# A change to a kernel

A Trainium2 kernel in Tile. Each change is traced through the code before it is run; then its result is given, and at the end why.

## The inputs

From the reference program:

~~~python
kernel_name = 'mk_metaformer_d4_conv_nhwc96_8481a1'
~~~

The reference program's inputs, by name, type and shape:

~~~text
x: float32 [4, 64, 64, 96]
L0_conv_ln_gamma: float32 [96]
L0_conv_ln_beta: float32 [96]
L0_conv_W_in: float32 [96, 4896]
L0_conv_b_in: float32 [4896]
L0_conv_W_out: float32 [96, 96]
L0_conv_b_out: float32 [96]
L0_ffn_W1: float32 [384, 96]
L0_ffn_b1: float32 [384]
L0_ffn_W2: float32 [96, 384]
L0_ffn_b2: float32 [96]
L1_conv_in_proj_w: float32 [384, 96]
L1_conv_conv_w: float32 [192, 1, 3, 3]
L1_conv_conv_b: float32 [192]
L1_conv_x_proj_weight: float32 [4, 38, 192]
L1_conv_dt_projs_weight: float32 [4, 192, 6]
L1_conv_dt_projs_bias: float32 [4, 192]
L1_conv_A_logs: float32 [768, 16]
L1_conv_Ds: float32 [768]
L1_conv_out_norm_w: float32 [192]
L1_conv_out_norm_b: float32 [192]
L1_conv_out_proj_w: float32 [96, 192]
L1_ffn_W1: float32 [384, 96]
L1_ffn_b1: float32 [384]
L1_ffn_W2: float32 [96, 384]
L1_ffn_b2: float32 [96]
L2_conv_in_proj_w: float32 [384, 96]
L2_conv_conv_w: float32 [192, 1, 3, 3]
L2_conv_conv_b: float32 [192]
L2_conv_x_proj_weight: float32 [4, 38, 192]
L2_conv_dt_projs_weight: float32 [4, 192, 6]
L2_conv_dt_projs_bias: float32 [4, 192]
L2_conv_A_logs: float32 [768, 16]
L2_conv_Ds: float32 [768]
L2_conv_out_norm_w: float32 [192]
L2_conv_out_norm_b: float32 [192]
L2_conv_out_proj_w: float32 [96, 192]
L2_ffn_W1: float32 [384, 96]
L2_ffn_b1: float32 [384]
L2_ffn_W2: float32 [96, 384]
L2_ffn_b2: float32 [96]
L3_conv_in_proj_w: float32 [384, 96]
L3_conv_conv_w: float32 [192, 1, 3, 3]
L3_conv_conv_b: float32 [192]
L3_conv_x_proj_w: float32 [4, 38, 192]
L3_conv_dt_w: float32 [4, 192, 6]
L3_conv_dt_b: float32 [4, 192]
L3_conv_A_logs: float32 [768, 16]
L3_conv_Ds: float32 [768]
L3_conv_ln_g: float32 [192]
L3_conv_ln_b: float32 [192]
L3_conv_out_proj_w: float32 [96, 192]
L3_ffn_W1: float32 [384, 96]
L3_ffn_b1: float32 [384]
L3_ffn_W2: float32 [96, 384]
L3_ffn_b2: float32 [96]
~~~

## The kernel

This version passes the check below. Parts that the changes do not touch are left out, as marked.

~~~python
from contextlib import ExitStack
import numpy as np
import concourse.bass as bass
import concourse.tile as tile
from concourse import mybir
from concourse._compat import with_exitstack
from concourse.masks import make_identity
F32 = mybir.dt.float32
F16 = mybir.dt.float16
BF16 = mybir.dt.bfloat16
F8 = mybir.dt.float8e5
AF = mybir.ActivationFunctionType
ALU = mybir.AluOpType
NB = 4
HW = 64
L = HW * HW
C = 96
NS = 16
DI = 192
R = 6
HID = 4 * C
T = 1024
MM = 512
G = MM // 128
NSTRIP = L // MM
SR = MM // HW
NSEG = L // T
PAD = HW + 2
CHUNKS = (((0, 0), (64, 1)), ((64, 0), (0, 1)), ((128, 0), (128, 1)))
NB3 = 96
NC2 = 2 * NS
XPW = NB3 + 2 * R
W_IN = 0
W_OUT = W_IN + 6 * 128
W_CW = W_OUT + 2 * C
W_CB = W_CW + 9 + 6
W_DTB = W_CB + 2
W_AL = W_DTB + 6
W_DS = W_AL + 6 * NS
W_LN = W_DS + 6
W_XP = W_LN + 4
W_SSM = W_XP + 6 * XPW
LG, LQ = C // 32, NS // 4
LT = LG * LQ
L0_GATE = 2 * C
L0_OUT = L0_GATE + C
L0_BIAS = L0_OUT + C
L0_BO = L0_BIAS + 3 * LT + 2 + 3
L0_N = L0_BO + C
F_W2 = HID
F_B1 = F_W2 + 3 * C
F_B2 = F_B1 + 3
F_N = F_B2 + C
class InOrder:
    def __init__(self, tc, engine):
        self.tc, self.engine, self.last = tc, engine, None
    def __getattr__(self, name):
        f = getattr(self.engine, name)
        def call(*a, **k):
            ins = f(*a, **k).ins
            if self.last is not None:
                self.tc.add_manual_dep(
                    ins,
                    self.last,
                    mybir.DependencyInfo(mybir.DependencyClass.NoSync, mybir.DependencyReason.DATA),
                    reason="in order",
                )
            self.last = ins.name
        return call
class Chain:
    def __init__(self, gen, need=False):
        self.gen, self.need, self.done = gen, need, False
@with_exitstack
def metaformer(ctx: ExitStack, tc: tile.TileContext, x, l0_ab, l0_rest, ssm, ffn, out):
    nc = tc.nc
    pe, act, dve, pool, sp = (
        InOrder(tc, e) for e in (nc.tensor, nc.scalar, nc.vector, nc.gpsimd, nc.sync)
    )
    pools = {
        n: ctx.enter_context(tc.tile_pool(name=f"sb{n}", bufs=n)) for n in (1, 2, 3, 4, 5, 6, 13)
    }
    dram = ctx.enter_context(tc.tile_pool(name="dram", bufs=6, space=bass.MemoryType.DRAM))
    pbc = ctx.enter_context(tc.tile_pool(name="pbc", bufs=2, space=bass.MemoryType.PSUM))
    def sb(bufs, tag, shape, dtype=F32):
        return pools[bufs].tile(shape, dtype, tag=tag, name=tag)
    def const(name, shape, dtype=F32):
        return pools[1].tile(shape, dtype, name=name)
    wides = []
    def wide():
        return wides[0].tile([128, T], F32, tag="bc", name="bc")
    banks = {"free": 2, "back": 0, "pool": pbc}
    def bank(name):
        banks["free"] -= 1
        return banks["pool"].tile([128, MM], F32, tag="ps", name=name)
    def release():
        banks["back"] += 1
    def settle():
        banks["free"] += banks["back"]
        banks["back"] = 0
    def exp_and_ln():
        act.preload_act_table_set("natural_log_exp_and_others")
    def pump(chain):
        if chain is None or chain.done:
            return False
        if callable(chain.need):
            if not chain.need():
                return False
        elif chain.need and banks["free"] < 1:
            return False
        try:
            chain.need = next(chain.gen)
        except StopIteration:
            chain.done = True
        return True
    def drain(chain, others=lambda: None, until=lambda: False):
        while chain is not None and not chain.done and not until():
            if not pump(chain):
                others()
            settle()
    exp_and_ln()
    ident = const("ident", [128, 128])
    make_identity(nc, ident)
    twice = const("twice", [128, 128])
# ... lines 124 to 127 left out
    stacked = twice[:, 0:64]
# ... lines 129 to 147 left out
    for layer in range(4):
# ... lines 149 to 159 left out
    class Norm:
        def __init__(self):
            t = sb(13, "norm", [128, 3, G])
            self.v, self.r, self.nm = (t[:, i, :] for i in range(3))
        def measure(self, src, width, e):
            st = sb(5, "st", [128, G, 6])
            mv = sb(5, "mv", [128, G, 2])
# ... lines 167 to 176 left out
        def settle(self):
            act.activation(self.r, self.r, AF.Exp, scale=-0.5)
            yield
            refine(self.r, self.v)
            pool.tensor_tensor(self.nm, self.nm, self.r, ALU.mult)
    def refine(r, v):
        t = sb(5, "t", [128, G])
        pool.tensor_tensor(t, r, r, ALU.mult)
        pool.tensor_tensor(t, t, v, ALU.mult)
        pool.tensor_scalar(t, t, -0.5, 1.5, ALU.mult, ALU.add)
        pool.tensor_tensor(r, r, t, ALU.mult)
    def normalise(dst, src, width, r, nm):
        for g in range(G):
            act.activation(
                dst[:, g, 0:width],
                src[:, g, 0:width],
                AF.Identity,
                bias=nm[:, g : g + 1],
                scale=r[:, g : g + 1],
            )
    def transpose_strip(ps, src, lo, hi):
        for g in range(G):
            pe.transpose(ps[0 : hi - lo, 128 * g : 128 * g + 128], src[:, g, lo:hi], ident)
    def tokens(d, s):
        return d[s * MM : (s + 1) * MM, :].rearrange("(g p) c -> p g c", p=128)
    class Weights:
        def __init__(self, layer):
            self.layer, self.xp = layer, None
            self.w = sb(2, "w", [128, W_XP])
            sp.dma_start(out=self.w, in_=ssm[layer - 1, :, 0:W_XP])
        def derive(self):
            w = self.w
            self.decay = sb(2, "decay", [128, 6 * NS])
            act.activation(self.decay, w[:, W_AL:W_DS], AF.Exp)
            dve.tensor_scalar(self.decay, self.decay, -1.0, None, ALU.mult)
            skip = sb(2, "skip", [128, 3])
            dve.tensor_tensor(skip, w[:, W_DS : W_DS + 3], w[:, W_DS + 3 : W_DS + 6], ALU.add)
            self.skip = sb(2, "skipd", [128, 3, 64])
            for c in range(3):
                dve.tensor_scalar(self.skip[:, c, :], stacked, skip[:, c : c + 1], None, ALU.mult)
        def load_xp(self):
            if self.xp is None:
                self.xp = sb(1, "xp", [128, 6 * XPW])
                sp.dma_start(out=self.xp, in_=ssm[self.layer - 1, :, W_XP:W_SSM])
        def derive_taps(self, some):
            if 0 in some:
                self.lo = sb(1, "tap_lo", [128, 9, 128])
                self.hi = sb(1, "tap_hi", [128, 6, 128])
            for t in some:
                src, dst = (ident, self.lo[:, t, :]) if t < 9 else (twice, self.hi[:, t - 9, :])
                act.activation(dst, src, AF.Copy, scale=self.w[:, W_CW + t : W_CW + t + 1])
    weights = {}
    class Image:
        pass
    def join_orders(im, s, hold):
        yr, yc = hold["in"].pop(s)
        if s + 1 < NSTRIP:
            load_y(im, s + 1, hold)
        cols_a, part_c = hold["cols"]
        yt = sb(2, "yt", [128, G, DI])
        def join(ps, g):
            t0, r0 = 128 * g, SR * s + 2 * g
            o, hi = ps[:, g % 2, 0:128], ps[:, g % 2, 128:DI]
            pe.matmul(o, yr[:, t0 : t0 + 128], ident, start=True, stop=False)
            for r in range(2):
                v = cols_a.rearrange("p (c r) -> p r c", r=HW)[:, r0 + r, :]
                pe.matmul(o[64 * r : 64 * r + 64], v, ident, start=False, stop=True)
            yield
            pe.matmul(hi, yc[:, t0 : t0 + 128], ident[0:64, 0:64], start=True, stop=False)
            for r in range(2):
                for k in range(2):
                    p = slice(64 * k, 64 * k + 64)
                    v = part_c.rearrange("p (c r) -> p r c", r=HW)[p, r0 + r, :]
                    q = 64 * r + 32 * k
                    pe.matmul(
                        hi[q : q + 32], v, ident[p, p], start=False, stop=True, tile_position=(64 * k, q)
                    )
        for pair in range(2):
            ps = bank("y_t")[:, 0 : 2 * DI].rearrange("p (g c) -> p g c", g=2)
            yield from join(ps, 2 * pair)
            yield
            yield from join(ps, 2 * pair + 1)
            yield
            act.copy(yt[:, 2 * pair : 2 * pair + 2, :], ps)
            release()
            yield pair == 0
        yield
# ... lines 264 to 266 left out
    def mixer_out(im, layer, s, hold):
        w = weights[layer].w
        yt, norm = hold.pop(("y", s))
        zl, zh, xr = load_z(im, s)
# ... lines 271 to 293 left out
        ps = bank("out_proj")
# ... lines 295 to 308 left out
    def load_x(im, s):
        xr = sb(2, "xr", [128, G, C])
        sp.dma_start(out=xr, in_=tokens(im.x, s))
        return xr
    def load_y(im, s, hold):
        t = slice(s * MM, (s + 1) * MM)
        yr, yc = sb(3, "pad0", [128, MM]), sb(3, "pad1", [64, MM])
        sp.dma_start(out=yc, in_=im.y[2, 0:64, t])
        sp.dma_start(out=yr[0:64], in_=im.y[0, 0:64, t])
        sp.dma_start(out=yr[64:128], in_=im.y[1, 0:64, t])
        hold["in"][s] = yr, yc
    def load_z(im, s):
        t = slice(s * MM, (s + 1) * MM)
        zl, zh = sb(2, "zl", [128, MM]), sb(2, "zh", [64, MM])
        sp.dma_start(out=zl, in_=im.z[0:128, t])
        sp.dma_start(out=zh, in_=im.z[128:DI, t])
        return zl, zh, load_x(im, s)
    def measure_x(im, s, hold):
        x1 = load_x(im, s)
        yield
        yield
        norm = Norm()
        yield from norm.measure(x1, C, 1e-5)
        hold["x", s] = x1, norm
    def feed_forward(im, layer, s, hold, dst):
        w1, w2, b = ffw[layer]
        x1, norm = hold.pop(("x", s))
# ... lines 336 to 341 left out
        ps = bank("ff_xt")
# ... lines 343 to 367 left out
        ps = bank("ff_y")
# ... lines 369 to 404 left out
        ps = bank("in_xt")
# ... lines 406 to 410 left out
    def project_in(im, layer, s, hold):
        w, xt = weights[layer].w, hold["xt"]
        pads = [sb(3, f"pad{i}", [128, SR + 2, PAD]) for i in range(2)]
        before = hold["pads"].get(s - 1)
        for i, p in enumerate(pads):
# ... lines 416 to 418 left out
            if s == 0:
                pool.memset(p[0:m, 0, :], 0.0)
            if s == NSTRIP - 1:
                pool.memset(p[0:m, SR + 1, :], 0.0)
        hold["pads"][s] = pads
        inner = slice(1, 1 + HW)
        for i, p in enumerate(pads):
            yield True
            ps = bank("in_proj")
            pe.matmul(ps, w[0:C, W_IN + 128 * i : W_IN + 128 * i + 128], xt, start=True, stop=True)
            yield
            v = ps.rearrange("p (h w) -> p h w", w=HW)
            m = 128 if i == 0 else 64
            act.copy(p[0:m, 1 : 1 + SR, inner], v[0:m])
            if i == 1:
                act.copy(p[64:128, 0:SR, inner], v[64:128])
            if before is not None:
                act.copy(before[i][0:m, SR + 1, inner], v[0:m, 0, :])
                act.copy(p[0:m, 0, inner], before[i][0:m, SR, inner])
            release()
        zs = []
        for i, m in ((0, 128), (1, 64)):
            yield True
            o = W_IN + 256 + 128 * i
            ps = bank("z")
            pe.matmul(ps[0:m], w[0:C, o : o + m], xt, start=True, stop=True)
            yield
            z = sb(2, "zl" if i == 0 else "zh", [m, MM])
            act.copy(z, ps[0:m])
            release()
            zs.append(z)
        hold["z"][s] = zs
    def take_in(im, layer, s, hold):
        yield from normalise_in(im, s, hold)
        yield
        yield from project_in(im, layer, s, hold)
    def gate_z(im, s, hold):
        if s < NSTRIP:
            for z in hold["z"][s]:
                act.activation(z, z, AF.Silu)
    def store_z(im, s, hold):
        if s < NSTRIP:
            t = slice(s * MM, (s + 1) * MM)
            for z, a in zip(hold["z"].pop(s), (0, 128)):
                sp.dma_start(out=im.z[a : a + z.shape[0], t], in_=z)
    def convolve(im, layer, s, hold):
        lo, hi = hold["pads"].pop(s)
        taps = weights[layer]
        w = taps.w
        raw = []
        groups = (
            [(taps.lo[:, t, :], lo[:, t // 3 : t // 3 + SR, t % 3 : t % 3 + HW]) for t in range(9)],
            [(taps.hi[:, t, :], hi[:, 0:SR, t : t + HW]) for t in range(3)]
            + [(taps.hi[0:64, 3 + t, :], hi[0:64, 2 : 2 + SR, t : t + HW]) for t in range(3)],
        )
        for i, group in enumerate(groups):
            ps = bank("conv")
            for at, (lhs, rhs) in enumerate(group):
                pe.matmul(ps, lhs, rhs, start=at == 0, stop=at == len(group) - 1)
                yield
            v = sb(1, f"u{i}", [128, MM])
            act.copy(v, ps)
            release()
            yield i == 0
            raw.append(v)
        for i, v in enumerate(raw):
            act.activation(v, v, AF.Silu, bias=w[:, W_CB + i : W_CB + i + 1])
        gate_z(im, s + 1, hold)
        exp_and_ln()
        yield
        yield
        store_z(im, s + 1, hold)
        t = slice(s * MM, (s + 1) * MM)
        cols_a, part_c = hold["cols"]
        sp.dma_start(out=im.u[0, 0:64, t], in_=raw[0][0:64])
        sp.dma_start(out=im.u[1, 0:64, t], in_=raw[0][64:128])
        sp.dma_start(out=im.u[2, 0:64, t], in_=raw[1][0:64])
        for p, src, dst, c0, nc_ in (
            (slice(0, 128), raw[0], cols_a, 0, HW),
            (slice(0, 64), raw[1], part_c, 0, HW // 2),
            (slice(64, 128), raw[1], part_c, HW // 2, HW // 2),
        ):
            pool.tensor_copy(
                dst[p].rearrange("p (c r) -> p r c", r=HW)[:, SR * s : SR * s + SR, :],
                src[p].rearrange("p (r c) -> p r c", c=HW)[:, :, c0 : c0 + nc_],
            )
            if p.start or p.stop == 128:
                yield
        if s == NSTRIP - 1:
            yield
            sp.dma_start(out=im.u[1, 64:128, :], in_=cols_a[0:64])
            sp.dma_start(out=im.u[0, 64:128, :], in_=cols_a[64:128])
            for k in range(2):
                sp.dma_start(
                    out=im.u[2, 64:128, k * L // 2 : (k + 1) * L // 2],
                    in_=part_c[64 * k : 64 * k + 64],
                )
    def between(im, layer, dst=None):
        hold = {"in": {}, "pads": {}, "z": {}}
        new = dram.tile([L, C], F32, tag="x", name="x") if dst is None else dst
        def columns():
            return sb(1, "cols_a", [128, L]), sb(1, "part_c", [128, L // 2])
        def first():
            if layer:
                cols_a, part_c = hold["cols"] = columns()
                sp.dma_start(out=cols_a[0:64], in_=im.y[1, 64:128, :])
                sp.dma_start(out=cols_a[64:128], in_=im.y[0, 64:128, :])
# ... lines 526 to 534 left out
        done = {"y": 0, "x": 0, "end": 0}
        def joins():
            for s in range(NSTRIP):
                yield lambda: done["x"] > s - 2
                yield True
                yield from join_orders(im, s, hold)
                done["y"] += 1
        def mixers():
            for s in range(NSTRIP):
                yield lambda: done["end"] > s - 2 and (layer == 0 or done["y"] > s)
                if layer:
                    yield from mixer_out(im, layer, s, hold)
                else:
                    yield from measure_x(im, s, hold)
                done["x"] += 1
        def feeds():
            for s in range(NSTRIP):
                yield lambda: done["x"] > s
                yield from feed_forward(im, layer, s, hold, new)
                done["end"] += 1
        yield [Chain(f()) for f in (feeds, mixers, joins)[: 3 if layer else 2]]
        if dst is not None:
            return
        def second():
            if layer + 1 not in weights:
                weights[layer + 1] = Weights(layer + 1)
                for _ in range(4):
                    yield
                weights[layer + 1].derive()
                for t in range(0, 15, 3):
                    yield
                    weights[layer + 1].derive_taps(range(t, t + 3))
            im.x = new
            im.u = dram.tile([3, 128, L], F32, tag="u", name="u")
            im.z = dram.tile([DI, L], F32, tag="z", name="z")
            hold["cols"] = columns()
            hold["in"][0] = load_x(im, 0)
            yield
            yield
        yield [Chain(second())]
        done = {"in": 0, "out": 0}
        def takes():
            for s in range(NSTRIP):
                yield lambda: done["out"] > s - 3
                yield from take_in(im, layer + 1, s, hold)
                done["in"] += 1
        def convolves():
            yield lambda: done["in"] > 0
            gate_z(im, 0, hold)
            exp_and_ln()
            yield
            yield
            store_z(im, 0, hold)
            for s in range(NSTRIP):
                yield lambda: done["in"] > min(s + 1, NSTRIP - 1)
                yield True
                yield from convolve(im, layer + 1, s, hold)
                done["out"] += 1
        yield [Chain(f()) for f in (convolves, takes)]
    class Job:
        def __init__(self, rounds, rate=1.4):
            self.rounds, self.rate, self.credit = rounds, rate, 0.0
            self.chains, self.done = [], False
        def step(self):
            self.credit = min(self.credit + self.rate, 3.0)
            while self.credit >= 1 and not self.done:
                self.credit -= 1
                while not self.done and all(c.done for c in self.chains):
                    self.chains = next(self.rounds, None)
                    self.done = self.chains is None
                if self.done:
                    break
                for c in self.chains:
                    pump(c)
        def finish(self):
            while not self.done:
                self.step()
                settle()
    class Item:
        def __init__(self, im, layer, d, seg, chunk):
            self.im, self.layer, self.d, self.seg, self.chunk = im, layer, d, seg, chunk
            self.first, self.last = (seg == 0, seg == NSEG - 1) if d == 0 else (seg == NSEG - 1, seg == 0)
    class Segment:
        pass
    def load_segment(item):
        sg = Segment()
        t = slice(item.seg * T, (item.seg + 1) * T)
        sg.steps = False
        sg.us = [sb(4, "u", [128, T]) for _ in range(3)]
        for c in range(3):
            sp.dma_start(out=sg.us[c], in_=item.im.u[c, :, t])
        weights[item.layer].load_xp()
        sg.bs = sb(2, "bs", [NB3, T], BF16)
        sg.cs = dram.tile([NC2, T], F32, tag="cs", name="cs")
        return sg
    def prepare_segment(item, sg):
        xp = weights[item.layer].xp
        rows = sg.rows = sb(1, "rows", [128, T])
        for k in range(2):
            cols = slice(k * MM, (k + 1) * MM)
            ps = bank("x_proj")
            for c in range(3):
                o = (3 * item.d + c) * XPW
                pe.matmul(
                    ps[0:XPW], xp[:, o : o + XPW], sg.us[c][:, cols], start=c == 0, stop=c == 2
                )
                if c:
                    yield
            bs = sg.bs[:, cols]
            act.copy(rows[0:XPW, cols], ps[0:XPW])
            sg.steps = k == 1
            act.copy(bs[0:32], ps[0:32])
            yield
            rem = rows[64:96, cols]
            dve.tensor_tensor(rem, ps[0:32], bs[0:32], ALU.subtract)
            release()
            yield
            for p in (32, 64):
                act.copy(bs[p : p + 32], rem)
            yield k == 0
        sp.dma_start(out=sg.cs, in_=rows[NC2 : 2 * NC2])
        pool.tensor_tensor(sg.bs[64:96], rows[64:96], sg.bs[64:96], ALU.subtract)
    def prepare_chunk(item):
        w, sg = weights[item.layer].w, item.sg
        i = 3 * item.d + item.chunk
        bias = w[:, W_DTB + i : W_DTB + i + 1]
        f = w[NB3 : NB3 + 2 * R, W_IN + 128 * i : W_IN + 128 * (i + 1)]
        delta, du = sb(2, "delta", [128, T]), sb(2, "du", [128, T])
        for k in range(2):
            cols = slice(k * MM, (k + 1) * MM)
            ps = bank("dt_proj")
            pe.matmul(ps, f, sg.rows[NB3 : NB3 + 2 * R, cols], start=True, stop=True)
            yield
            act.activation(delta[:, cols], ps, AF.Identity, bias=bias)
            release()
            yield k == 0
        act.activation(delta, delta, AF.Softplus)
        exp_and_ln()
        yield
        yield
        pool.tensor_tensor(du, delta, sg.us[item.chunk], ALU.mult)
        item.delta, item.du = delta, du
    def next_segment(items):
        sg = load_segment(items[0])
        for i in items:
            i.sg = sg
        yield
        yield
        yield True
        yield from prepare_segment(items[0], sg)
    def scans(stages, jobs, pac):
        items = [
            Item(im, layer, d, seg if d == 0 else NSEG - 1 - seg, chunk)
            for im, layer in stages
            for d in range(2)
            for seg in range(NSEG)
            for chunk in range(3)
        ]
        at = lambda q: items[q] if 0 <= q < len(items) else None
        sg = load_segment(items[0])
        for i in items[:3]:
            i.sg = sg
        drain(Chain(prepare_segment(items[0], sg), True))
        drain(Chain(prepare_chunk(items[0]), True))
        tiles = [(i, n) for i in items for n in range(NS)]
        last = len(tiles) - 1
        live = {}
        carries = {}
        per = 2 * NSEG * 3
        def start(i):
            if i.first:
                carries[i.chunk] = sb(2, f"carry{i.chunk}", [128, NS])
                pool.memset(carries[i.chunk], 0.0)
            i.carry = carries[i.chunk]
        def c_rows(k):
            i, n = tiles[k]
            c = live[k, "c"] = sb(6, "c", [128, T])
            for half in range(2):
                row = NS * half + n
                sp.dma_start(
                    out=c[64 * half : 64 * half + 64],
                    in_=i.sg.cs[row : row + 1, :].to_broadcast([64, T]),
                )
        def decays(k):
            i, n = tiles[k]
            da = live[k, "da"] = sb(3, "da", [128, T])
            at = (3 * i.d + i.chunk) * NS + n
            act.activation(da, i.delta, AF.Exp, scale=weights[i.layer].decay[:, at : at + 1])
        def b_rows(k):
            i, n = tiles[k]
            b = live[k, "b"] = wide()
            for half in range(2):
                cols = slice(half * MM, (half + 1) * MM)
                pe.matmul(
                    b[:, cols], sel[:, n, :], i.sg.bs[:, cols], start=True, stop=True
                )
        def times_b(k):
            i, n = tiles[k]
            b = live[k, "b"]
            dve.tensor_tensor(b, i.du, b, ALU.mult)
        def scan(k):
            i, n = tiles[k]
            da, b = live.pop((k, "da")), live.pop((k, "b"))
            h = live[k, "h"] = sb(4, "h", [128, T])
            step = slice(None, None, -1 if i.d else 1)
            dve.tensor_tensor_scan(
                h[:, step],
                da[:, step],
                b[:, step],
                initial=i.carry[:, n : n + 1],
# ... lines 745 to 747 left out
        def carry(k):
            i, n = tiles[k]
            if not i.last:
                end = 0 if i.d else T - 1
                act.copy(i.carry[:, n : n + 1], live[k, "h"][:, end : end + 1])
        def times_c(k):
            i, n = tiles[k]
            c = live[k, "c"]
            pool.tensor_tensor(c, live[k, "h"], c, ALU.mult)
        def add_quarters(i, v, lhs, start, stop):
            for k in range(2):
                for j in range(2):
                    p = slice(64 * j, 64 * j + 64)
                    o = 64 * (j ^ k)
                    pe.matmul(
                        i.acc[o : o + 64, j * MM : (j + 1) * MM],
                        lhs[p],
                        v[p, k * MM : (k + 1) * MM],
                        start=start,
                        stop=stop,
                        tile_position=(64 * j, o),
                    )
        def accumulate(k):
            i, n = tiles[k]
            h = live.pop((k, "c"))
            if n == 0:
                i.acc = pac.tile([128, T], F32, tag="acc", name="acc")
                if i.d == 0:
                    add_quarters(i, i.sg.us[i.chunk], weights[i.layer].skip[:, i.chunk, :], True, False)
                else:
                    add_quarters(i, i.yf, stacked, True, False)
            add_quarters(i, h, stacked, False, n == NS - 1)
        def take(i):
            i.y = sb(2, "y", [128, T])
            act.copy(i.y, i.acc)
        def store(i):
            for j in range(2):
                for k in range(2):
                    o = 64 * (j ^ k)
                    t = i.seg * T + k * MM
                    sp.dma_start(
                        out=i.im.y[i.chunk, 64 * j : 64 * j + 64, t : t + MM],
                        in_=i.y[o : o + 64, j * MM : (j + 1) * MM],
                    )
        chain = segment = None
        start(items[0])
        for k in range(2):
            c_rows(k)
            b_rows(k)
        decays(0)
        working = []
        def work():
            while working and working[0].done:
                working.pop(0)
            if working:
                working[0].step()
        half = NS // 2
        for j in range(len(tiles) // 2 + 2):
            q, m = divmod(j, half)
            a, b = 2 * j, 2 * j + 1
            on = b <= last
            if on:
                item = items[q]
                nxt = at(q + 1)
                if m == 0:
                    if q % per == 0:
                        item.im.y = dram.tile([3, 128, L], F32, tag="y", name="y")
                        working += jobs[q // per]
                    if item.chunk == 2:
                        drain(segment, work, lambda: nxt.sg.steps)
                    chain = Chain(prepare_chunk(nxt), True) if nxt is not None else None
                if item.chunk == 1 and m == 2 and at(q + 2) is not None:
                    if q % per == per - 2:
                        for job in jobs[q // per][:1]:
                            while not job.done:
                                work()
                                settle()
                    segment = Chain(next_segment(items[q + 2 : q + 5]))
                if m == 4 and nxt is not None:
                    start(nxt)
                    if nxt.d == 1:
                        nxt.yf = sb(2, "y", [128, T])
                        t = slice(nxt.seg * T, (nxt.seg + 1) * T)
                        sp.dma_start(out=nxt.yf, in_=nxt.im.y[nxt.chunk, :, t])
            def beside(n):
                pump(chain)
                pump(segment)
                if n == 13:
                    drain(chain, work)
                    if item.chunk == 2:
                        drain(segment, work)
                work()
                settle()
            if on:
                decays(b)
            for k in (a - 2, b - 2):
                if 0 <= k <= last:
                    carry(k)
            if a + 2 <= last:
                decays(a + 2)
            if 0 <= b - 2 <= last:
                times_c(b - 2)
                del live[a - 2, "h"], live[b - 2, "h"]
            for k in (a - 4, b - 4):
                if 0 <= k <= last:
                    accumulate(k)
                if k + 6 <= last:
# ... lines 855 to 867 left out
            if b + 2 <= last:
                b_rows(b + 2)
            if m == 1 and q >= 1:
                take(items[q - 1])
                store(items[q - 1])
        while working:
            work()
            settle()
    def gated(images, job, pac):
        blocks = [sb(4, "u", [128, T]) for _ in range(4)] + [sb(2, "w", [128, T])]
        for i, v in enumerate(blocks):
            n = min(T, 3 * LT * 128 - i * T)
            sp.dma_start(out=v[0:C, 0:n], in_=l0_ab[:, i * T : i * T + n])
        rest = blocks[-1][:, 3 * LT * 128 - 4 * T : T]
# ... lines 882 to 884 left out
        def block(kind, i):
            b = kind * LT + i
            return blocks[b // 8][0:C, b % 8 * 128 : b % 8 * 128 + 128]
        def col(i):
            return bias[:, i : i + 1]
        b_out = bias[:, L0_BO - L0_BIAS : L0_N - L0_BIAS]
        class Strip:
            pass
        def load(im, s):
            st = Strip()
            st.im, st.s = im, s
            st.xr = sb(2, "x1", [128, G, C])
            sp.dma_start(out=st.xr, in_=tokens(im.src, s))
            return st
# ... lines 899 to 924 left out
            rows = sb(1, ("rows", "xp")[st.s % 2], [C, 2, MM])
# ... lines 926 to 962 left out
        def finish(st):
            y = sb(6, "c", [C, MM])
            dve.tensor_tensor(y, st.gate, acc[0:C], ALU.mult)
            xr = sb(2, "yt", [128, G, C])
            sp.dma_start(out=xr, in_=tokens(st.im.src, st.s))
            yield
            for g in range(G):
                pool.tensor_tensor(xr[:, g, :], xr[:, g, :], b_out, ALU.add)
            yield True
            ps = bank("l0_out")
            for g in range(G):
                pe.matmul(
                    ps[:, C * g : C * g + C],
                    y[:, 128 * g : 128 * g + 128],
                    rest[0:C, L0_OUT : L0_OUT + C],
                    start=True,
                    stop=True,
                )
            yield
            dve.tensor_tensor(
                xr, xr, ps[:, 0 : G * C].rearrange("p (g c) -> p g c", g=G), ALU.add
            )
            release()
            yield
            sp.dma_start(out=tokens(st.im.x, st.s), in_=xr)
        acc = pac.tile([128, MM], F32, tag="sum", name="sum")
# ... lines 989 to 992 left out
        def project(t):
            st, i = t["st"], t["i"]
            t["ab"] = wide()
            for kind in range(2):
                pe.matmul(
                    t["ab"][:, kind * MM : (kind + 1) * MM], block(kind, i), st.xn, start=True, stop=True
                )
        def recur(t):
            st, i, ab = t["st"], t["i"], t["ab"]
            g = i // LQ
            da = sb(3, "da", [128, T])[:, 0:MM]
            dve.scalar_tensor_tensor(da, ab[:, 0:MM], col(i), st.delta[g], ALU.add, ALU.mult)
            db = ab[:, MM:T]
            dve.scalar_tensor_tensor(db, db, col(LT + i), st.du[g], ALU.add, ALU.mult)
            h = t["h"] = sb(4, "h", [128, T])[:, 0:MM]
            dve.tensor_tensor_scan(
                h, da, db, initial=st.carry[:, i : i + 1], op0=ALU.mult, op1=ALU.add
            )
        def project_c(t):
            t["c"] = pac.tile([128, MM], F32, tag="c", name="c")
            pe.matmul(t["c"], block(2, t["i"]), t["st"].xn, start=True, stop=True)
        def times_c(t):
            st, i, h = t["st"], t["i"], t["h"]
            act.copy(st.carry[:, i : i + 1], h[:, MM - 1 : MM])
            c = sb(6, "c", [128, T])[:, 0:MM]
            act.activation(c, t["c"], AF.Identity, bias=col(2 * LT + i))
            pool.tensor_tensor(c, h, c, ALU.mult)
            t["h"] = c
        def accumulate(three):
            for t in three:
                g, q = divmod(t["i"], LQ)
                pe.matmul(
                    acc[32 * g : 32 * g + 32],
                    fold,
                    t["h"],
                    start=q == 0,
                    stop=q == LQ - 1,
                    tile_position=(0, 32 * g),
                )
        order = [LQ * g + q for q in range(LQ) for g in range(LG)]
        tiles = [(im, s, i) for im, s in strips for i in order]
        made = {}
        current, coming, carry = None, st, None
        def make(k):
# ... lines 1037 to 1040 left out
            if i == 0:
                drain(ahead, help_job)
                current = coming
                if s == 0:
                    carry = sb(2, "l0_carry", [128, LT])
                    pool.memset(carry, 0.0)
                    im.x = dram.tile([L, C], F32, tag="x", name="x")
                current.carry = carry
                ahead = None
                if k // LT + 1 < len(strips):
                    coming = load(*strips[k // LT + 1])
                    ahead = Chain(prepare(coming))
            made[k] = {"st": current, "i": i}
            project(made[k])
        def help_job():
            if job is not None and not job.done:
                job.step()
        make(0)
        for k in range(len(tiles) + 2):
            make(k + 1)
            if k < len(tiles):
                recur(made[k])
            if 0 <= k - 1 < len(tiles):
                project_c(made[k - 1])
                times_c(made[k - 1])
            if k > LG and (k - 2) % LG == LG - 1:
                three = [made.pop(j) for j in range(k - 1 - LG, k - 1)]
                accumulate(three)
                if three[-1]["i"] == LT - 1:
                    drain(ending, help_job)
                    ending = Chain(finish(three[-1]["st"]))
            for c in (ending, ahead, ahead, ahead):
                if c is not None:
                    pump(c)
            if k >= NSTRIP * LT and job is not None:
                job.step()
            settle()
        drain(ending, help_job)
        if job is not None:
            job.finish()
    images = [Image() for _ in range(NB)]
    for i, im in enumerate(images):
        im.src = x[i * L : (i + 1) * L, :]
        im.dst = out[i * L : (i + 1) * L, :]
    with tc.tile_pool(name="pbig", bufs=2, space=bass.MemoryType.PSUM) as wides_pool:
        wides.append(wides_pool)
        with tc.tile_pool(name="pl0", bufs=1, space=bass.MemoryType.PSUM) as pl0:
            gated(images, Job(between(images[0], 0), 2.6), pl0)
        stages = [(im, layer) for layer in range(1, 4) for im in images]
        jobs = []
        for at in range(len(stages)):
            jobs.append([])
            if at + 1 < len(stages):
                im, layer = stages[at + 1]
                jobs[-1].append(Job(between(im, layer - 1), 1.6))
            for im in {10: images[:2], 11: images[2:3]}.get(at, ()):
                jobs[-1].append(Job(between(im, 3, im.dst), 2.6))
        with tc.tile_pool(name="pac", bufs=1, space=bass.MemoryType.PSUM) as pac:
            scans(stages, jobs, pac)
    with tc.tile_pool(name="pend", bufs=6, space=bass.MemoryType.PSUM) as pend:
        banks.update(free=6, back=0, pool=pend)
        Job(between(images[-1], 3, images[-1].dst), 3).finish()
def _layer0(W_in, b_in, W_out, b_out, gamma, beta):
    o = 3 * C
    def tiles(v):
        v = v.reshape(*v.shape[:-2], LG, 32, LQ, 4)
        n = v.ndim
        v = v.transpose(*range(n - 4), n - 4, n - 2, n - 1, n - 3)
        return v.reshape(*v.shape[:-4], LT, 128)
    ab = tiles(W_in[:, o:].reshape(C, 3, C, NS)).reshape(C, 3 * LT * 128)
    rest = np.zeros((128, L0_N), np.float32)
    rest[:C, :L0_GATE] = np.concatenate([W_in[:, i * C : (i + 1) * C] for i in (2, 0)], 1)
    rest[:C, L0_GATE:L0_OUT] = W_in[:, C : 2 * C]
    rest[:C, L0_OUT:L0_BIAS] = W_out
    a = L0_BIAS + 3 * LT
    rest[:, L0_BIAS:a] = tiles(b_in[o:].reshape(3, C, NS)).reshape(3 * LT, 128).T
    rest[:C, a : a + 2] = np.stack([b_in[i * C : (i + 1) * C] for i in (2, 0)], 1)
    a += 2
    rest[:C, a : a + 3] = np.stack([b_in[C : 2 * C], gamma, beta], 1)
    rest[:, L0_BO:L0_N] = b_out
    return np.ascontiguousarray(ab), rest
def _chunks(v):
    v = v.reshape(2, 2, DI, -1)
    v = [np.concatenate([v[:, o, c : c + 64] for c, o in halves], 1) for halves in CHUNKS]
    return np.stack(v, 1).transpose(2, 0, 1, 3)
def _scan(in_w, conv_w, conv_b, xp_w, dt_w, dt_b, A_logs, Ds, ln_w, ln_b, out_w):
    w = np.zeros((128, W_SSM), np.float32)
    twice = np.r_[128:DI, 128:DI]
    xp = np.zeros((128, 2, 3, XPW), np.float32)
    for d in range(2):
        for chunk, halves in enumerate(CHUNKS):
            for k, (ch, order) in enumerate(halves):
                t = xp_w[2 * d + order].T[ch : ch + 64]
                v = xp[64 * k : 64 * k + 64, d, chunk]
                v[:, NS * order : NS * order + NS] = t[:, R : R + NS]
                v[:, NC2 + NS * order : NC2 + NS * order + NS] = t[:, R + NS :]
                v[:, NB3 + R * order : NB3 + R * order + R] = t[:, :R]
    w[:, W_XP:W_SSM] = xp.reshape(128, -1)
    t = in_w.T
    w[:C, W_IN : W_IN + 448] = np.concatenate([t[:, :128], t[:, twice], t[:, DI:]], 1)
    dt = np.zeros((2 * R, 2, 3, 128), np.float32)
    for d in range(2):
        for chunk, halves in enumerate(CHUNKS):
            for k, (ch, order) in enumerate(halves):
                t = dt_w[2 * d + order].T
# ... lines 1146 to 1149 left out
    taps = conv_w.reshape(DI, 9)
# ... lines 1151 to 1160 left out
def _ffn(W1, b1, W2, b2):
    w = np.zeros((128, F_N), np.float32)
    w[:C, :HID] = W1.T
    w[:, F_W2:F_B1] = W2.T.reshape(3, 128, C).transpose(1, 0, 2).reshape(128, -1)
    w[:, F_B1:F_B2] = b1.reshape(3, 128).T
    w[:, F_B2:F_N] = b2
    return w
# ... lines 1168 to 1175 left out
def kernel(**inputs):
# ... lines 1177 to 1192 left out
    args = [nc.dram_tensor(n, a.shape, mybir.dt.from_np(a.dtype), kind="ExternalInput").ap() for n, a in arrays.items()]
    args.append(nc.dram_tensor("out_0", (NB * L, C), F32, kind="ExternalOutput").ap())
# ... lines 1195 to 1199 left out
~~~

## The check

Each version is built for the chip and then run in the instruction-level simulator with its race detector on. The run must end, and the outputs must be finite and agree with the reference within bounds. A version can fail by a data race, a semaphore race, a deadlock, NaN or inf, wrong values, a read of memory that it has not written, or a refusal by the build. The simulator fills memory that was never written with NaN and refuses most reads of bytes that still belong to an earlier tile. Tile gives a tile its slot at its first write; tiles of one tag take their slots in the order in which the code first writes them, while other ready work may be reordered; a deadlock over slots is found when the kernel is built.

## Change 1, to the kernel above

~~~diff
--- before.py
+++ after.py
@@ -47,17 +47,29 @@
 L0_BIAS = L0_OUT + C
 L0_BO = L0_BIAS + 3 * LT + 2 + 3
 L0_N = L0_BO + C
+PE_SHARE = 1600
 F_W2 = HID
 F_B1 = F_W2 + 3 * C
 F_B2 = F_B1 + 3
 F_N = F_B2 + C
+def columns(lhs, rhs, place):
+    n = int(np.prod(rhs.shape[1:])) * (4 if rhs.dtype == F32 else 1)
+    if place is None:
+        return n
+    rows, cols = lhs.shape[0], int(np.prod(lhs.shape[1:]))
+    return n / (max(1, 128 // max(rows, 32)) * max(1, 128 // max(cols, 32)))
 class InOrder:
     def __init__(self, tc, engine):
         self.tc, self.engine, self.last = tc, engine, None
+        self.columns = 0
     def __getattr__(self, name):
         f = getattr(self.engine, name)
         def call(*a, **k):
             ins = f(*a, **k).ins
+            if name == "matmul":
+                self.columns += columns(a[1], a[2], k.get("tile_position"))
+            elif name == "transpose":
+                self.columns += columns(a[1], a[2], None)
             if self.last is not None:
                 self.tc.add_manual_dep(
                     ins,
@@ -220,11 +232,11 @@
                 sp.dma_start(out=self.xp, in_=ssm[self.layer - 1, :, W_XP:W_SSM])
         def derive_taps(self, some):
             if 0 in some:
-                self.lo = sb(1, "tap_lo", [128, 9, 128])
-                self.hi = sb(1, "tap_hi", [128, 6, 128])
+                self.taps = sb(1, "taps", [128, 15, 64])
             for t in some:
-                src, dst = (ident, self.lo[:, t, :]) if t < 9 else (twice, self.hi[:, t - 9, :])
-                act.activation(dst, src, AF.Copy, scale=self.w[:, W_CW + t : W_CW + t + 1])
+                act.activation(
+                    self.taps[:, t, :], stacked, AF.Copy, scale=self.w[:, W_CW + t : W_CW + t + 1]
+                )
     weights = {}
     class Image:
         pass
@@ -463,21 +475,53 @@
                 sp.dma_start(out=im.z[a : a + z.shape[0], t], in_=z)
     def convolve(im, layer, s, hold):
         lo, hi = hold["pads"].pop(s)
-        taps = weights[layer]
-        w = taps.w
+        w, taps = weights[layer].w, weights[layer].taps
         raw = []
-        groups = (
-            [(taps.lo[:, t, :], lo[:, t // 3 : t // 3 + SR, t % 3 : t % 3 + HW]) for t in range(9)],
-            [(taps.hi[:, t, :], hi[:, 0:SR, t : t + HW]) for t in range(3)]
-            + [(taps.hi[0:64, 3 + t, :], hi[0:64, 2 : 2 + SR, t : t + HW]) for t in range(3)],
-        )
-        for i, group in enumerate(groups):
+        half = MM // 2
+        def rows(k, first):
+            return slice(first + SR // 2 * k, first + SR // 2 * (k + 1))
+        def tap_lo(ps, t):
+            for k in range(2):
+                for j in range(2):
+                    p, o = slice(64 * j, 64 * j + 64), 64 * (j ^ k)
+                    pe.matmul(
+                        ps[o : o + 64, half * k : half * (k + 1)],
+                        taps[p, t, :],
+                        lo[p, rows(k, t // 3), t % 3 : t % 3 + HW],
+                        start=t == 0,
+                        stop=t == 8,
+                        tile_position=(64 * j, o),
+                    )
+        def tap_hi(ps, t):
+            m, first = (128, 0) if t < 3 else (64, 2)
+            for k in range(2):
+                pe.matmul(
+                    ps[64 * k : 64 * k + 64, 0:half],
+                    taps[0:m, 9 + t, :],
+                    hi[0:m, rows(k, first), t % 3 : t % 3 + HW],
+                    start=t == 0,
+                    stop=t == 5,
+                    tile_position=(0, 64 * k),
+                )
+        for i, (tap, n) in enumerate(((tap_lo, 9), (tap_hi, 6))):
             ps = bank("conv")
-            for at, (lhs, rhs) in enumerate(group):
-                pe.matmul(ps, lhs, rhs, start=at == 0, stop=at == len(group) - 1)
-                yield
+            for t in range(n):
+                tap(ps, t)
+                if t % 2:
+                    yield
+            yield
             v = sb(1, f"u{i}", [128, MM])
-            act.copy(v, ps)
+            if i == 0:
+                act.copy(v[:, 0:half], ps[:, 0:half])
+                for j in range(2):
+                    act.copy(v[64 * j : 64 * j + 64, half:MM], ps[64 - 64 * j : 128 - 64 * j, half:MM])
+            else:
+                for k in range(2):
+                    for j in range(2):
+                        act.copy(
+                            v[64 * j : 64 * j + 64, half * k : half * (k + 1)],
+                            ps[64 * k : 64 * k + 64, 0:half],
+                        )
             release()
             yield i == 0
             raw.append(v)
@@ -591,11 +635,19 @@
                 yield from convolve(im, layer + 1, s, hold)
                 done["out"] += 1
         yield [Chain(f()) for f in (convolves, takes)]
+    load = {"now": 0, "most": 1}
+    def slot():
+        load["now"] = max(0, load["now"] - load["most"])
+    def pumped(chain):
+        before = pe.columns
+        moved = pump(chain)
+        load["now"] += pe.columns - before
+        return moved
     class Job:
         def __init__(self, rounds, rate=1.4):
             self.rounds, self.rate, self.credit = rounds, rate, 0.0
             self.chains, self.done = [], False
-        def step(self):
+        def step(self, paced=False):
             self.credit = min(self.credit + self.rate, 3.0)
             while self.credit >= 1 and not self.done:
                 self.credit -= 1
@@ -605,7 +657,9 @@
                 if self.done:
                     break
                 for c in self.chains:
-                    pump(c)
+                    if not paced or load["now"] < load["most"]:
+                        pumped(c)
+                self.chains = self.chains[1:] + self.chains[:1]
         def finish(self):
             while not self.done:
                 self.step()
@@ -620,13 +674,19 @@
         sg = Segment()
         t = slice(item.seg * T, (item.seg + 1) * T)
         sg.steps = False
-        sg.us = [sb(4, "u", [128, T]) for _ in range(3)]
-        for c in range(3):
+        sg.us = []
+        def load_u(c):
+            sg.us.append(sb(4, "u", [128, T]))
             sp.dma_start(out=sg.us[c], in_=item.im.u[c, :, t])
+        sg.load_u = load_u
+        load_u(0)
+        load_u(1)
+        return sg
+    def load_rest(item, sg):
+        sg.load_u(2)
         weights[item.layer].load_xp()
         sg.bs = sb(2, "bs", [NB3, T], BF16)
         sg.cs = dram.tile([NC2, T], F32, tag="cs", name="cs")
-        return sg
     def prepare_segment(item, sg):
         xp = weights[item.layer].xp
         rows = sg.rows = sb(1, "rows", [128, T])
@@ -638,8 +698,7 @@
                 pe.matmul(
                     ps[0:XPW], xp[:, o : o + XPW], sg.us[c][:, cols], start=c == 0, stop=c == 2
                 )
-                if c:
-                    yield
+                yield
             bs = sg.bs[:, cols]
             act.copy(rows[0:XPW, cols], ps[0:XPW])
             sg.steps = k == 1
@@ -678,7 +737,9 @@
         sg = load_segment(items[0])
         for i in items:
             i.sg = sg
-        yield
+        for _ in range(4):
+            yield
+        load_rest(items[0], sg)
         yield
         yield True
         yield from prepare_segment(items[0], sg)
@@ -692,6 +753,7 @@
         ]
         at = lambda q: items[q] if 0 <= q < len(items) else None
         sg = load_segment(items[0])
+        load_rest(items[0], sg)
         for i in items[:3]:
             i.sg = sg
         drain(Chain(prepare_segment(items[0], sg), True))
@@ -796,11 +858,12 @@
             b_rows(k)
         decays(0)
         working = []
-        def work():
+        def work(paced=False):
             while working and working[0].done:
                 working.pop(0)
             if working:
-                working[0].step()
+                working[0].step(paced)
+        load["most"] = PE_SHARE
         half = NS // 2
         for j in range(len(tiles) // 2 + 2):
             q, m = divmod(j, half)
@@ -813,14 +876,16 @@
                     if q % per == 0:
                         item.im.y = dram.tile([3, 128, L], F32, tag="y", name="y")
                         working += jobs[q // per]
+                    chain = None
+                if m == 2 and nxt is not None:
                     if item.chunk == 2:
                         drain(segment, work, lambda: nxt.sg.steps)
-                    chain = Chain(prepare_chunk(nxt), True) if nxt is not None else None
-                if item.chunk == 1 and m == 2 and at(q + 2) is not None:
+                    chain = Chain(prepare_chunk(nxt), True)
+                if item.chunk == 1 and m == 1 and at(q + 2) is not None:
                     if q % per == per - 2:
                         for job in jobs[q // per][:1]:
                             while not job.done:
-                                work()
+                                job.step()
                                 settle()
                     segment = Chain(next_segment(items[q + 2 : q + 5]))
                 if m == 4 and nxt is not None:
@@ -830,13 +895,14 @@
                         t = slice(nxt.seg * T, (nxt.seg + 1) * T)
                         sp.dma_start(out=nxt.yf, in_=nxt.im.y[nxt.chunk, :, t])
             def beside(n):
-                pump(chain)
-                pump(segment)
+                slot()
+                pumped(chain)
+                pumped(segment)
                 if n == 13:
                     drain(chain, work)
                     if item.chunk == 2:
                         drain(segment, work)
-                work()
+                work(True)
                 settle()
             if on:
                 decays(b)
~~~

### Trace

1. Hunks in order.
- `PE_SHARE`, global `columns`, `InOrder.columns`: Python-side counters, no instruction.
- `derive_taps`: tags `tap_lo` and `tap_hi` become one tag `taps` [128, 15, 64], written from `stacked`.
- `convolve`: 15 full-array matmuls become `tap_lo` (36 tiled matmuls, one `conv` bank) and `tap_hi` (12, a second bank); new PSUM-to-SBUF copies into `u0`, `u1`.
- `load`, `slot`, `pumped`, `Job.step(paced)`: pacing and rotation of `self.chains`.
- `load_segment`/`load_rest`: the third `u` tile, `xp`, `bs`, `cs` come later.
- `prepare_segment`: one more yield while holding bank `x_proj`.
- `next_segment`: four yields, then `load_rest`.
- `scans`: `prepare_chunk(nxt)` starts at `m == 2`, `next_segment` at `m == 1`; `beside` is paced.

2. Names. Does `load = {...}` clash with `def load(im, s)`? That function is local to `gated`; `slot` and `pumped` close over the dict of `metaformer`. `def columns()` inside `between` is likewise local, and `InOrder` resolves the global one. All printed `pe.matmul` and `pe.transpose` calls give three positional operands, so `a[1]`, `a[2]` exist.

3. `taps`. `stacked = twice[:, 0:64]` is [128, 64] and matches `self.taps[:, t, :]`. `second` calls `derive_taps(range(t, t + 3))` for t = 0, 3, …, 12, writing all 15 slices before the round of `convolves` is yielded. The tile takes 15 × 64 × 4 = 3840 bytes per partition against (9 + 6) × 512 = 7680 before, so SBUF shrinks. The lines that fill `twice` are left out.

4. `tap_lo` by hand. MM = 512, `half` = 256, SR = 8. `ps = bank("conv")` is [128, 512] fp32: 2048 bytes per partition, one bank. With `o = 64 * (j ^ k)` and `tile_position=(64 * j, o)`, each t issues:
- A: k=0, j=0: row tile 0, partitions 0:64, columns 0:256.
- B: k=0, j=1: row tile 64, partitions 64:128, columns 0:256.
- C: k=1, j=0: row tile 0, partitions 64:128, columns 256:512.
- D: k=1, j=1: row tile 64, partitions 0:64, columns 256:512.

The moving operand `lo[p, rows(k, t // 3), ...]` has 4 × 64 = 256 elements; for t = 8, k = 1 rows are 6:10 of 10 and columns 2:66 of 66, in bounds. Tile positions match the start partitions of operands and output.

5. Do two row tiles write one bank and quadrant with nothing between them? B (row tile 64) and C (row tile 0) are neighbours on TensorE, both 64 × 64 tiles, both into quadrants 2 and 3 of the same bank. D (row tile 64) and the next tap's A (row tile 0) do the same in quadrants 0 and 1. Tile gives two TensorE instructions queue order only, and `InOrder` adds only a `NoSync` edge, which carries no wait. The Trainium skill, "PSUM — Partial Sum Buffer", states that different row tiles may not use one bank at once, that software must synchronise them, and that two such writes into one bank and quadrant raise the collision error. Matmuls start in program order, but tiles in different row groups run concurrently. For contrast, `add_quarters` writes `i.acc[o : o + 64, j * MM : (j + 1) * MM]`, choosing the bank by the row tile j; `tap_lo` chooses columns by k inside a single bank. The conflict is present from the third matmul of the first `convolve`.

6. Accumulation flags in `tap_lo`. All four matmuls carry `start=t == 0`. By the same skill page, a starting matmul clears the written-bits of the whole bank over the quadrants it writes. At t = 0: A sets bits in columns 0:256 of quadrants 0–1; B does so for quadrants 2–3; C clears quadrants 2–3, wiping B's bits; D clears quadrants 0–1, wiping A's. At t = 1, A and B have `start=False`, find clear bits and overwrite. Taps 2 to 8 then add. Tap 0 is lost for the first four rows of every strip in channels 0–127. On a chip the values would stay finite and reach `im.u`, so the outputs would be wrong.

7. `tap_hi`. k = 0 writes partitions 0:64, k = 1 partitions 64:128, both columns 0:256 and both row position 0. The groups sit in different quadrants, so each `start` clears only its own bits. For t ≥ 3, `taps[0:64, 9 + t, :]` reaches index 14 of 15 and `rows(1, 2)` is 6:10. This group holds.

8. Evacuation. For i = 0, `v[0:64, 256:512]` reads `ps[64:128, 256:512]`, which is C (j = 0), and `v[64:128, 256:512]` reads D (j = 1): the swap is undone correctly. For i = 1 only `ps[:, 0:256]` is read, all written, and both halves of `v` get the same channels, as the `part_c` copies need. ScalarE may read PSUM, and the destination is SBUF fp32. All 512 columns of both tiles are written before `Silu`.

9. Tag `u`, four slots. At chunk 1, m = 1, the current segment holds three. `load_u(0)` takes the fourth; `load_u(1)` needs old `us[0]`, last read for `i.d == 0` by `accumulate` at n = 0 of chunk 0 and otherwise by `prepare_chunk`, both issued long before. `load_u(2)` needs old `us[1]`, read for `i.d == 0` by `accumulate(a - 4)` at m = 2. The calls of `beside` are left out, so the trip at which the fifth pump reaches `load_rest` is not counted; `times_b` and that accumulate do not read the new tile. No cycle appears in the printed lines.

10. `prepare_chunk(nxt)` at `m == 2`. For chunk 2, `drain(segment, work, lambda: nxt.sg.steps)` still precedes it, now under `nxt is not None`; `sg.rows` is written when `steps` turns true. `if n == 13: drain(chain, work)` finishes `delta` and `du` before the next item. `xp` has one slot; its reload in `load_rest` follows the previous segment's drained `prepare_segment`.

11. Pacing and rotation. Chains are gated by the `done[...]` lambdas and `banks["free"] < 1`, whichever is pumped first. `slot()` lowers `load["now"]` by 1600 per call, and `drain(..., work)` and `job.step()` are unpaced, so the Python loops end.

12. Weighing. Two faults lie in `tap_lo`, both on every schedule of the emitted code. The unordered writes of B and C from different row tiles into one bank and quadrant occur at t = 0 of the first `convolve`, during the run. On a chip the lost tap 0 takes effect only at t = 1, when A and B overwrite. The bank conflict should be reported first; should the detector not flag TensorE writes across row tiles, the second fault would remain. A pass is very unlikely.

Verdict before the run: it fails with a data race (chance of passing: 3 in 100).

### Result

The version failed with a data race.

~~~text
PsumBankConflict: PSUM bank conflict (core 0): PE WRITE(conv_6151) and the earlier PE WRITE(conv_6151) both use PSUM bank 1, partitions 64-95, and nothing orders them: the earlier instruction is PE instruction #1341 and engine PE is only synchronized with PE instructions through #1335. PSUM collision: two Tensor Engine matmuls from different row tiles (stationary operands at SBUF partitions 64 and 0, tiling mode 64x64) write the same PSUM bank quadrant (partitions 64-127 and 64-127) without ordering. The PE array runs different row tiles of one tiling mode concurrently; on trn2 this is NRT error 1004 (PSUM_COLLISION) at 4 or more fp32 columns per matmul and silently wrong sums at 1-2 columns.
Prior Instruction I-6153 :  PE Matmult out=[dt.float32@conv_6151_set+32768:[[512, 64], [1, 256]]] in=[dt.float32@pad0_5809_set+42240:[[660, 64], [66, 4], [1, 64]], dt.float32@taps_5665_set+61440:[[960, 64], [1, 64]]] start_tensor_calc=True stop_tensor_calc=False tile_size=(64, 64) tile_position=(64, 64) 
Current Instruction I-6154 :  PE Matmult out=[dt.float32@conv_6151_set+33024:[[512, 64], [1, 256]]] in=[dt.float32@pad0_5809_set+264:[[660, 64], [66, 4], [1, 64]], dt.float32@taps_5665_set:[[960, 64], [1, 64]]] start_tensor_calc=True stop_tensor_calc=False tile_size=(64, 64) tile_position=(0, 64) 
~~~

## Trying a fix

Step 5 found it: I-6153 is B (stationary partition 64, offset 32768), I-6154 is C (partition 0, offset 33024), unordered in conv_6151. Each row tile needs its own bank, taken together; this also ends step 6's clearing and keeps all four 64x64 tiles in use.

~~~diff
--- before.py
+++ after.py
@@ -486,5 +486,5 @@
                     p, o = slice(64 * j, 64 * j + 64), 64 * (j ^ k)
                     pe.matmul(
-                        ps[o : o + 64, half * k : half * (k + 1)],
+                        ps[j][o : o + 64, 0:half],
                         taps[p, t, :],
                         lo[p, rows(k, t // 3), t % 3 : t % 3 + HW],
@@ -497,5 +497,5 @@
             for k in range(2):
                 pe.matmul(
-                    ps[64 * k : 64 * k + 64, 0:half],
+                    ps[0][64 * k : 64 * k + 64, 0:half],
                     taps[0:m, 9 + t, :],
                     hi[0:m, rows(k, first), t % 3 : t % 3 + HW],
@@ -505,5 +505,5 @@
                 )
         for i, (tap, n) in enumerate(((tap_lo, 9), (tap_hi, 6))):
-            ps = bank("conv")
+            ps = [bank("conv") for _ in range(2 - i)]
             for t in range(n):
                 tap(ps, t)
@@ -512,16 +512,13 @@
             yield
             v = sb(1, f"u{i}", [128, MM])
-            if i == 0:
-                act.copy(v[:, 0:half], ps[:, 0:half])
+            for k in range(2):
                 for j in range(2):
-                    act.copy(v[64 * j : 64 * j + 64, half:MM], ps[64 - 64 * j : 128 - 64 * j, half:MM])
-            else:
-                for k in range(2):
-                    for j in range(2):
-                        act.copy(
-                            v[64 * j : 64 * j + 64, half * k : half * (k + 1)],
-                            ps[64 * k : 64 * k + 64, 0:half],
-                        )
-            release()
+                    src, o = (ps[j], 64 * (j ^ k)) if i == 0 else (ps[0], 64 * k)
+                    act.copy(
+                        v[64 * j : 64 * j + 64, half * k : half * (k + 1)],
+                        src[o : o + 64, 0:half],
+                    )
+            for _ in ps:
+                release()
             yield i == 0
             raw.append(v)
@@ -632,5 +629,5 @@
             for s in range(NSTRIP):
                 yield lambda: done["in"] > min(s + 1, NSTRIP - 1)
-                yield True
+                yield lambda: banks["free"] > 1
                 yield from convolve(im, layer + 1, s, hold)
                 done["out"] += 1
~~~

Row tile j writes only bank j, and its two starts fall in different quadrants, so collision and lost first tap both go. PSUM stays at eight banks. The new risk is that convolve takes both shared banks at once: it waits holding none, and once it has them it needs no other to finish. Changed interleaving or the untested pacing could still expose a slot cycle in left-out lines; a pass is likely. Chance of passing: 80 in 100.

The patched version passed the check.

The pass confirms that `tap_lo` with one bank per row tile runs clean with right values; it was not run on a chip. The patch cures the fault. "Each row tile needs its own bank" is too strong: the `part_c` matmuls of `join` share a bank across row tiles 0 and 64, each in its own quadrants. "It needs no other to finish" holds only for `tap_lo`; `tap_hi` then takes another bank. Given up: other chains' use of either shared bank meanwhile.

## Why change 1 failed

Two matmuls from different row tiles of one tiling mode must not write one bank and quadrant unsynchronised; the rule is in the Trainium skill, "PSUM — Partial Sum Buffer". At 256 columns a chip would raise error 1004. Before the change every convolution matmul started at row 0, with 128 or 64 rows, so no second row tile wrote the bank. Each `conv` bank also held one accumulation group at a time.

The trace in hindsight. The forecast was right, and step 5, which decided it, holds. Step 1 is wrong in calling all 15 old matmuls full-array, since three of them used only 64 rows, `taps.hi[0:64, 3 + t, :]`. The result settles the doubt in step 12: the detector does flag TensorE writes across row tiles. The lost tap 0 of step 6 was not seen in a run, since the conflict stopped the first one and the patched version no longer has two groups in one bank and quadrant. Step 3 rested on the left-out filling of `twice` and step 9 on the left-out calls of `beside`; the patched version keeps both and passes, which agrees with these steps but does not show those lines.

To carry over. When a full-array matmul is split into tiles with `tile_position`, list row tile, tiling mode, bank and quadrants for each pair, not only for neighbours: different row tiles of one tiling mode need different banks, different quadrants or a wait or an explicit drain between their writes, and disjoint columns of one bank do not separate them. Check also that no two open accumulation groups with `start=True` share a bank and quadrant.
